# A change to a kernel

A Trainium2 kernel in Tile for eight cores. Each change is traced through the code before it is run; then its result is given, and at the end why.

## The inputs

From the reference program:

~~~python
kernel_name = 'mk_recurrent_d1_jaxref_r8_1856e0'
~~~

The reference program's inputs, by name, type and shape, before any split over the cores:

~~~text
L0_attn_x: bfloat16 [2, 1024, 512]
L0_attn_w_qkv: bfloat16 [1536, 512]
L0_attn_b_qkv: bfloat16 [1536]
L0_attn_w_out: bfloat16 [512, 512]
L0_attn_b_out: bfloat16 [512]
L0_ffn_w_gate: bfloat16 [8, 170, 64]
L0_ffn_w_up: bfloat16 [8, 170, 64]
L0_ffn_w_down: bfloat16 [8, 64, 170]
~~~

## The kernel

This version passes the check below.

~~~python
import numpy as np
import ml_dtypes
import concourse.bass as bass
import concourse.tile as tile
from concourse import mybir
from concourse.masks import make_identity
BF = mybir.dt.bfloat16
F32 = mybir.dt.float32
AF = mybir.ActivationFunctionType
ALU = mybir.AluOpType
AX = mybir.AxisListType
def input_shard_spec():
    return {"L0_attn_x": ("core_a", None, None)}
def _oct_struct():
    triples = [(1, 2, 3), (1, 4, 5), (1, 7, 6), (2, 4, 6), (2, 5, 7), (3, 4, 7), (3, 6, 5)]
    s = np.zeros((8, 8, 8), np.int64)
    s[0, 0, 0] = 1
    for i in range(1, 8):
        s[0, i, i] = 1
        s[i, 0, i] = 1
        s[i, i, 0] = -1
    for a, b, c in triples:
        for x, y, z in ((a, b, c), (b, c, a), (c, a, b)):
            s[x, y, z] = 1
            s[y, x, z] = -1
    return s
OCT = _oct_struct()
def _sign(i, k):
    return int(OCT[i ^ k, i, k])
def _tables():
    bf = ml_dtypes.bfloat16
    pos = np.arange(1024, dtype=np.float64)
    kal = np.zeros((4, 5, 4, 2, 1024), np.float32)
    qal = np.zeros((4, 5, 4, 2, 1024), np.float32)
    for r in range(4):
        for g in range(2):
            for j in range(4):
                v = (2.0 ** (-(8 * r + 2 * j + g + 1) / 4.0)) * pos
                a1 = v.astype(bf).astype(np.float64)
                a2 = (v - a1).astype(bf).astype(np.float64)
                a3 = (v - a1 - a2).astype(bf).astype(np.float64)
                kal[r, 0, j, g] = 1.0
                kal[r, 1, j, g] = a1
                kal[r, 2, j, g] = a2
                kal[r, 3, j, g] = a3
                kal[r, 4, j, g] = 1.0
                qal[r, 1:4, j, g] = 1.0
                qal[r, 4, j, g] = -v
    signs = np.zeros((128, 4), np.float32)
    for v, (s0, s1) in enumerate(((1, 1), (1, -1), (-1, 1), (-1, -1))):
        signs[:64, v] = s0
        signs[64:, v] = s1
    mk = np.zeros((128, 2, 128), np.float32)
    for p in range(128):
        mk[p, 0, p + 1 :] = -1e30
        mk[p, 1, :p] = -1e30
    return kal.astype(bf), qal.astype(bf), signs, mk.astype(bf)
VAR = {(1, 1): 0, (1, -1): 1, (-1, 1): 2, (-1, -1): 3}
def kernel(tc, ins, outs):
    nc = tc.nc
    x = ins["L0_attn_x"]
    wqkv = ins["L0_attn_w_qkv"]
    bqkv = ins["L0_attn_b_qkv"]
    wout = ins["L0_attn_w_out"]
    bout = ins["L0_attn_b_out"]
    wg, wu, wd = ins["L0_ffn_w_gate"], ins["L0_ffn_w_up"], ins["L0_ffn_w_down"]
    out = outs[0]
    kal_np, qal_np, signs_np, mk_np = _tables()
    t_kal = nc.inline_tensor(kal_np, name="t_kal")
    t_qal = nc.inline_tensor(qal_np, name="t_qal")
    t_signs = nc.inline_tensor(signs_np, name="t_signs")
    t_mk = nc.inline_tensor(mk_np, name="t_mk")
    groups = [list(range(8))]
    with (
        tc.sbuf_pool(name="const", bufs=1) as cp,
        tc.sbuf_pool(name="work", bufs=2) as wp,
        tc.sbuf_pool(name="pexp", bufs=6) as pp,
        tc.psum_pool(name="ps_s", bufs=3) as ps_s,
        tc.psum_pool(name="ps_st", bufs=2) as ps_st,
        tc.psum_pool(name="ps_o", bufs=1) as ps_o,
        tc.psum_pool(name="ps_m", bufs=2) as ps_m,
    ):
        pid = nc.sync.partition_id()
        r4 = pid % 4
        gpid = nc.gpsimd.partition_id()
        gr4 = gpid % 4
        tb4 = nc.tensor.partition_id() // 4 * 4
        xt = cp.tile([128, 8, 512], BF, name="xt")
        xv = x[0].rearrange("(t p) d -> p t d", p=128)
        nc.sync.dma_start(out=xt[:, 0:2], in_=xv[:, 0:2])
        nc.scalar.dma_start(out=xt[:, 2:4], in_=xv[:, 2:4])
        wq3 = cp.tile([128, 3, 512], BF, name="wq3")
        nc.sync.dma_start(
            out=wq3[:], in_=wqkv.rearrange("(k r) c -> r k c", k=3)[bass.ds(r4 * 128, 128)]
        )
        nc.scalar.dma_start(out=xt[:, 4:6], in_=xv[:, 4:6])
        nc.scalar.dma_start(out=xt[:, 6:8], in_=xv[:, 6:8])
        b3 = cp.tile([128, 3, 1], BF, name="b3")
        nc.sync.dma_start(
            out=b3[:], in_=bqkv.rearrange("(k r o) -> r k o", k=3, o=1)[bass.ds(r4 * 128, 128)]
        )
        mk = cp.tile([128, 2, 128], BF, name="mk")
        nc.sync.dma_start(out=mk[:], in_=t_mk[:])
        ident = cp.tile([128, 128], BF, name="ident")
        eps = cp.tile([128, 1], F32, name="eps")
        nc.gpsimd.memset(eps[:], 1e-5)
        warm = cp.tile([128, 1], F32, name="warm")
        nc.scalar.activation(warm[:], eps[:], AF.Sqrt)
        make_identity(nc, ident[:])
        kaug = cp.tile([128, 2, 1024], BF, name="kaug")
        nc.gpsimd.memset(kaug[:].rearrange("p g q -> p (g q)").bitcast(F32), 0.0)
        qp = cp.tile([128, 2, 4, 1024], BF, name="qp")
        nc.gpsimd.memset(qp[:].rearrange("p g j q -> p (g j q)").bitcast(F32), 0.0)
        nc.gpsimd.dma_start(
            out=kaug[0:20], in_=t_kal[bass.ds(gr4, 1)].rearrange("o r j g q -> (o r j) g q")
        )
        for j in range(4):
            nc.gpsimd.dma_start(
                out=qp[j : 17 + j : 4, :, j],
                in_=t_qal[bass.ds(gr4, 1)].rearrange("o r j g q -> (o r) j g q")[:, j],
            )
        wgu = cp.tile([85, 2, 2, 8, 64], BF, name="wgu")
        for m, w in enumerate((wg, wu)):
            for h in range(2):
                nc.scalar.dma_start(out=wgu[:, m, h], in_=w.rearrange("j (h p) d -> h p j d", h=2)[h])
        wdn = cp.tile([128, 4, 170], BF, name="wdn")
        nc.scalar.dma_start(out=wdn[:], in_=wd.rearrange("(t j) d o -> (j d) t o", j=2))
        signs = cp.tile([128, 4], F32, name="signs")
        nc.sync.dma_start(out=signs[:], in_=t_signs[:])
        wo = cp.tile([128, 4, 512], BF, name="wo")
        nc.sync.dma_start(out=wo[:], in_=wout.rearrange("(t p) c -> p t c", p=128))
        xo = cp.tile([128, 2, 512], BF, name="xo")
        for h in range(2):
            nc.sync.dma_start(out=xo[:, h], in_=x[0, bass.ds(512 * h + r4 * 128, 128), :])
        bo = cp.tile([128, 512], BF, name="bo")
        nc.gpsimd.memset(bo[:].bitcast(F32), 0.0)
        nc.sync.dma_start(out=bo[0:1, :], in_=bout.rearrange("(o c) -> o c", o=1))
        ones_f = cp.tile([128, 128], F32, name="ones_f")
        nc.gpsimd.memset(ones_f[:], 1.0)
        ones_r = cp.tile([128, 128], BF, name="ones_r")
        nc.gpsimd.memset(ones_r[:], 0.0)
        nc.gpsimd.memset(ones_r[0:1, :], 1.0)
        mt = cp.tile([128, 8, 2, 128], BF, name="mt")
        nc.gpsimd.memset(mt[:].rearrange("p t g c -> p (t g c)").bitcast(F32), 0.0)
        vv = cp.tile([128, 8, 8, 18], BF, name="vv")
        nc.gpsimd.memset(vv[:, :, :, 16:18], 1.0)
        zeros = cp.tile([128, 128], BF, name="zeros")
        nc.gpsimd.memset(zeros[:], 0.0)
        bias = cp.tile([128, 3], F32, name="bias")
        def st_tile(shape, dt):
            return ps_st.tile(shape, dt, name="st", tag="st")
        def s_tile(shape, dt):
            return ps_s.tile(shape, dt, name="s", tag="s")
        def m_tile(shape, dt):
            return ps_m.tile(shape, dt, name="m", tag="m")
        rr = [0]
        def h_tile(shape, dt):
            rr[0] ^= 1
            return (s_tile if rr[0] else st_tile)(shape, dt)
        mv = cp.tile([128, 8, 2], F32, name="mv")
        rstd = cp.tile([128, 8], F32, name="rstd")
        nmr = cp.tile([128, 8], F32, name="nmr")
        xn = cp.tile([128, 8, 512], BF, name="xn")
        xnT = cp.tile([128, 4, 1024], BF, name="xnT")
        xoT = cp.tile([128, 4, 4, 256], BF, name="xoT")
        def ln(ts, eng):
            for t in ts:
                st6 = wp.tile([128, 6], F32, name="st6", tag="st6", bufs=4)
                nc.vector.bn_stats(out=st6[:], in_=xt[:, t])
                nc.vector.bn_aggr(out=mv[:, t], in_=st6[:])
            a, b = ts[0], ts[-1] + 1
            sd = wp.tile([128, b - a], F32, name="sd", tag="sd")
            nc.scalar.activation(sd[:], mv[:, a:b, 1], AF.Sqrt, bias=eps[:])
            nc.vector.reciprocal(rstd[:, a:b], sd[:])
            nc.vector.scalar_tensor_tensor(
                out=nmr[:, a:b], in0=mv[:, a:b, 0], scalar=-1.0, in1=rstd[:, a:b], op0=ALU.mult, op1=ALU.mult
            )
            for t in ts:
                eng.tensor_scalar(
                    xn[:, t], xt[:, t], rstd[:, t : t + 1], nmr[:, t : t + 1], op0=ALU.mult, op1=ALU.add
                )
        def xT(t):
            ps = s_tile([128, 2, 4, 128], BF)
            for u in range(2):
                for c in range(4):
                    nc.tensor.transpose(ps[:, u, c], xn[:, t + u, 128 * c : 128 * c + 128], ident[:])
            return ps
        wqkT = cp.tile([128, 2, 4, 128], BF, name="wqkT")
        wvT = cp.tile([128, 4, 128], BF, name="wvT")
        perm = ident[:].rearrange("p (j g d) -> p g d j", j=4, g=2)
        for kind in (1, 0):
            ps = h_tile([128, 4, 128], F32)
            for c in range(4):
                nc.tensor.matmul(
                    ps[:, c].rearrange("p (g d j) -> p g d j", g=2, j=4), wq3[:, kind, 128 * c : 128 * c + 128], perm,
                    start=True, stop=True,
                )
            nc.scalar.copy(wqkT[:, kind], ps[:])
        permc = cp.tile([128, 128], BF, name="permc")
        nc.vector.tensor_copy(permc[:].rearrange("p (g d j) -> p g d j", g=2, j=4), perm)
        ps = h_tile([128, 2], F32)
        nc.tensor.matmul(ps[:], permc[:], b3[:, 0:2].rearrange("p k o -> p (k o)"), start=True, stop=True)
        nc.scalar.copy(bias[:, 0:2], ps[:])
        nc.gpsimd.tensor_copy(bias[:, 2:3], b3[:, 2])
        ps = h_tile([128, 4, 128], BF)
        for c in range(4):
            nc.tensor.transpose(ps[:, c], wq3[:, 2, 128 * c : 128 * c + 128], ident[:])
        nc.scalar.copy(wvT[:], ps[:])
        qd = cp.tile([128, 2, 1024], BF, name="qd")
        def proj(hf):
            cs = slice(512 * hf, 512 * hf + 512)
            for kind in (1, 0):
                ps = h_tile([128, 512], F32)
                for c in range(4):
                    nc.tensor.matmul(ps[:], wqkT[:, kind, c], xnT[:, c, cs], start=(c == 0), stop=(c == 3))
                for g in range(2):
                    gs = slice(64 * g, 64 * g + 64)
                    if kind == 1:
                        nc.scalar.activation(kaug[64:128, g, cs], ps[gs], AF.Identity, bias=bias[gs, 1:2])
                    else:
                        nc.vector.tensor_scalar(
                            qd[64:128, g, cs], ps[gs], bias[gs, 0:1], 0.25, op0=ALU.add, op1=ALU.mult
                        )
            for j in range(4):
                eng = (nc.sync, nc.gpsimd, nc.scalar, nc.sync)[j]
                eng.dma_start(out=qp[64 + j : 128 : 4, :, j, cs], in_=qd[64 + j : 128 : 4, :, cs])
            ps = h_tile([128, 4, 128], F32)
            for u in range(4):
                t = 4 * hf + u
                for c in range(4):
                    nc.tensor.matmul(
                        ps[:, u], xnT[:, c, 128 * t : 128 * t + 128], wvT[:, c], start=(c == 0), stop=(c == 3)
                    )
            nc.scalar.copy(
                vv[:, 4 * hf : 4 * hf + 4, :, 0:16], ps[:].rearrange("p u (h d) -> p u h d", h=8)
            )
        def turn(t, eng):
            ps = xT(t)
            eng(xnT[:, :, 128 * t : 128 * t + 256].rearrange("p c (u q) -> p u c q", u=2), ps[:])
        def own_dma(hf):
            nc.sync.dma_start(
                out=xoT[:, :, 0, 128 * hf : 128 * hf + 128], in_=xnT[:, :, bass.ds(512 * hf + r4 * 128, 128)]
            )
        sums = cp.tile([128, 3], F32, name="sums")
        nc.gpsimd.memset(sums[:], 0.0)
        junk = cp.tile([128, 1024], BF, name="junk")
        mean = cp.tile([128, 3], F32, name="mean")
        thr = cp.tile([128, 3], F32, name="thr")
        nthr = cp.tile([128, 3], F32, name="nthr")
        prod = cp.tile([128, 2], F32, name="prod")
        zhalf = prod[:, 1:2]
        tgu = cp.tile([85, 2, 2, 512], BF, name="tgu")
        wgu_f = wgu[:].rearrange("p m h j d -> p m h (j d)")
        tdn = cp.tile([128, 4, 170], BF, name="tdn")
        tT = cp.tile([128, 4, 2, 2, 170], BF, name="tT")
        aD = cp.tile([85, 2, 4, 512], BF, name="aD")
        woT = cp.tile([128, 4, 512], BF, name="woT")
        def ternary(dst, src, m, np_):
            tmp = wp.tile(list(src.shape), BF, name="tern", tag="tern")
            nc.vector.tensor_scalar(tmp[:], src, nthr[0:np_, m : m + 1], None, op0=ALU.is_lt)
            nc.vector.scalar_tensor_tensor(
                out=dst, in0=src, scalar=thr[0:np_, m : m + 1], in1=tmp[:], op0=ALU.is_gt, op1=ALU.subtract
            )
        def absums():
            for m in range(2):
                nc.scalar.activation(
                    junk[0:85], wgu[:, m].rearrange("p h j d -> p (h j d)"), AF.Abs, accum_out=sums[0:85, m : m + 1]
                )
            nc.scalar.activation(
                junk[:, 0:680], wdn[:].rearrange("p t o -> p (t o)"), AF.Abs, accum_out=sums[:, 2:3]
            )
        def scales():
            ps = m_tile([128, 3], F32)
            nc.tensor.matmul(ps[:], ones_f[:], sums[:], start=True, stop=True)
            nc.vector.tensor_scalar(mean[:], ps[:], 1.0 / 87040.0, None, op0=ALU.mult)
            nc.vector.tensor_scalar(thr[:], mean[:], 0.5, None, op0=ALU.mult)
            nc.vector.tensor_scalar(nthr[:], mean[:], -0.5, None, op0=ALU.mult)
            nc.vector.tensor_mul(prod[:, 0:1], mean[:, 0:1], mean[:, 1:2])
            nc.vector.scalar_tensor_tensor(
                out=prod[:, 1:2], in0=prod[:, 0:1], scalar=0.25, in1=mean[:, 2:3], op0=ALU.mult, op1=ALU.mult
            )
            for m in range(2):
                ternary(tgu[:, m], wgu_f[:, m], m, 85)
            ternary(tdn[:], wdn[:], 2, 128)
        def prep():
            for v in range(1, 4):
                nc.gpsimd.tensor_scalar(
                    xoT[:, :, v], xoT[:, :, 0], signs[:, v : v + 1], 1.0, op0=ALU.mult, op1=ALU.mult
                )
            for m in range(2):
                ps = m_tile([128, 4, 2, 86], BF)
                for jp in range(4):
                    for h in range(2):
                        nc.tensor.transpose(
                            ps[:, jp, h, 0:85], tgu[:, m, h, 128 * jp : 128 * jp + 128], ident[0:85, 0:85]
                        )
                nc.vector.tensor_copy(
                    tT[:, :, 0, m].rearrange("p j (h o) -> p j h o", h=2), ps[:, :, :, 0:85]
                )
                yield
            nc.sync.dma_start(out=tT[0:64, :, 1], in_=tT[64:128, :, 0])
            nc.sync.dma_start(out=tT[64:128, :, 1], in_=tT[0:64, :, 0])
            for c2 in range(2):
                ps = m_tile([128, 2, 4, 128], BF)
                for u in range(2):
                    c = 2 * c2 + u
                    for t in range(4):
                        nc.tensor.transpose(ps[:, u, t], wo[:, t, 128 * c : 128 * c + 128], ident[:])
                psf = ps[:].rearrange("p u t c -> p u (t c)")
                (nc.vector.tensor_copy if c2 == 0 else nc.scalar.copy)(woT[:, 2 * c2 : 2 * c2 + 2], psf)
                yield
            ps = m_tile([85, 2, 4, 128], BF)
            for h in range(2):
                for t in range(4):
                    nc.tensor.transpose(ps[:, h, t], tdn[:, t, 85 * h : 85 * h + 85], ident[:])
            psf = ps[:].rearrange("p h t c -> p h (t c)")
            nc.vector.tensor_copy(aD[:, :, 0], psf)
            nc.scalar.mul(aD[:, :, 1], psf, -1.0)
            nc.gpsimd.tensor_copy(aD[:, :, 2:4], aD[:, :, 0:2])
            yield
        ln([0, 1], nc.vector)
        turn(0, nc.vector.tensor_copy)
        ln([2, 3], nc.vector)
        turn(2, nc.scalar.copy)
        absums()
        proj(0)
        own_dma(0)
        ln([4, 5], nc.vector)
        ln([6, 7], nc.vector)
        nc.scalar.activation(warm[:], eps[:], AF.Exp)
        scales()
        turn(4, nc.vector.tensor_copy)
        turn(6, nc.scalar.copy)
        proj(1)
        own_dma(1)
        gout = cp.tile([128, 2, 512], F32, name="gout")
        hbs = [cp.tile([128, 8, 170], BF, name=f"hb{t}") for t in range(2)]
        hTs = [cp.tile([85, 16, 128], BF, name=f"hT{t}") for t in range(2)]
        def gate(tt, k):
            ps = m_tile([128, 2, 170], F32)
            for c in range(4):
                J = (2 * c) ^ k
                v = VAR[(_sign(2 * c, k), _sign(2 * c + 1, k))]
                nc.tensor.matmul(
                    ps[:], xoT[:, c, v, 128 * tt : 128 * tt + 128], tT[:, J // 2, J % 2],
                    start=(c == 0), stop=(c == 3),
                )
            th = wp.tile([128, 170], F32, name="th", tag="th")
            nc.scalar.activation(th[:], ps[:, 0], AF.Tanh, scale=thr[:, 0:1])
            gu = wp.tile([128, 2, 170], F32, name="gu", tag="gu")
            nc.scalar.copy(gu[:], ps[:])
            pr = wp.tile([128, 170], F32, name="pr", tag="pr")
            nc.gpsimd.tensor_mul(pr[:], gu[:, 0], gu[:, 1])
            pt_ = wp.tile([128, 170], F32, name="pt_", tag="pt_")
            nc.gpsimd.tensor_mul(pt_[:], pr[:], th[:])
            nc.gpsimd.tensor_add(hbs[tt][:, k], pt_[:], pr[:])
        def hturn(tt, q):
            ps = m_tile([85, 8, 128], BF)
            for u in range(8):
                nc.tensor.transpose(
                    ps[:, u], hbs[tt][:].rearrange("p k (h o) -> p (k h) o", h=2)[:, 8 * q + u], ident[:]
                )
            nc.vector.tensor_copy(hTs[tt][:, 8 * q : 8 * q + 8], ps[:])
        def down(tt, kk):
            ps = m_tile([128, 128], F32)
            n = 0
            for i in range(8):
                k0, k1 = 2 * kk, 2 * kk + 1
                j0, j1 = i ^ k0, i ^ k1
                b0 = j0 + (0 if _sign(i, k0) > 0 else 8)
                b1 = j1 + (0 if _sign(i, k1) > 0 else 8)
                while b1 < b0:
                    b1 += 16
                for h in range(2):
                    rhs = aD[:, h].rearrange("p s c -> p (s c)")
                    step = b1 - b0
                    rhs = rhs.rearrange("p (b d) -> p b d", d=64)[:, b0 : b1 + 1 : step]
                    nc.tensor.matmul(
                        ps[:].rearrange("p (a d) -> p a d", a=2), hTs[tt][:, 2 * i + h], rhs,
                        start=(n == 0), stop=(n == 15),
                    )
                    n += 1
            tz = wp.tile([128, 128], F32, name="tz", tag="tz")
            nc.scalar.activation(tz[:], ps[:], AF.Tanh, scale=zhalf)
            zc = wp.tile([128, 128], F32, name="zc", tag="zc")
            nc.scalar.mul(zc[:], ps[:], zhalf)
            nc.gpsimd.tensor_mul(tz[:], tz[:], zc[:])
            nc.gpsimd.tensor_add(gout[:, tt, 128 * kk : 128 * kk + 128], tz[:], zc[:])
        def ffn_pieces():
            A, B = 1, 0
            P = [(gate, A, k) for k in range(5)] + [(hturn, A, 0)] + [(gate, A, k) for k in range(5, 8)]
            P += [(gate, B, 0), (hturn, A, 1), (gate, B, 1)]
            P += [(down, A, 0), (gate, B, 2), (down, A, 1), (gate, B, 3), (down, A, 2), (gate, B, 4), (down, A, 3)]
            P += [(hturn, B, 0), (gate, B, 5), (gate, B, 6), (gate, B, 7)]
            P += [None, (hturn, B, 1), (down, B, 0), (down, B, 1), (down, B, 2), (down, B, 3)]
            return P
        osend = [cp.tile([128, 8, 128], BF, name=f"osend{h}") for h in range(2)]
        orecv = [cp.tile([128, 8, 128], BF, name=f"orecv{h}") for h in range(2)]
        def max_pieces(c):
            return [(u, ch, j) for u in range(2) for ch in range(1 if c < 2 else 2) for j in range(4)]
        def s_width(c, u, ch):
            return min(128 * (2 * c + u + 1) - 512 * ch, 512)
        def s_piece(c, g, u, ch, j):
            qt = 2 * c + u
            n = s_width(c, u, ch)
            ps = s_tile([128, 512], F32)
            nc.tensor.matmul(
                ps[:, 0:n], qp[:, g, j, 128 * qt : 128 * qt + 128], kaug[:, g, 512 * ch : 512 * ch + n],
                start=True, stop=128 * qt - 512 * ch >= n, skip_group_check=True,
            )
            return ps
        def s_mask(c, u, ch, ps):
            diag = 128 * (2 * c + u) - 512 * ch
            if diag < 512:
                nc.tensor.matmul(
                    ps[:, diag : diag + 128], ident[:], mk[:, 0], start=False, stop=True, skip_group_check=True
                )
        pms = {}
        def s_max(c, g, u, ch, j, ps):
            n = s_width(c, u, ch)
            qt = 2 * c + u
            if c < 2:
                nc.vector.tensor_reduce(
                    out=mt[:, qt, g, j : j + 1], in_=ps[:, 0:n], axis=AX.X, op=ALU.max, negate=True
                )
                return
            if (c, g) not in pms:
                pms[c, g] = wp.tile([128, 2, 4, 2], F32, name="pm", tag="pm")
            nc.vector.tensor_reduce(
                out=pms[c, g][:, u, j, ch : ch + 1], in_=ps[:, 0:n], axis=AX.X, op=ALU.max
            )
        def max_combine(c, g):
            if c >= 2:
                nc.vector.tensor_reduce(
                    out=mt[:, 2 * c : 2 * c + 2, g, 0:4],
                    in_=pms[c, g][:], axis=AX.X, op=ALU.max, negate=True,
                )
        def max_post(c, g):
            ps = m_tile([128, 2, 128], BF)
            for u in range(2):
                nc.tensor.transpose(ps[:, u], mt[:, 2 * c + u, g], ident[:])
            mr = wp.tile([4, 256], BF, name="mr", tag="mr")
            nc.vector.tensor_copy(mr[:], ps[0:4].rearrange("p u q -> p (u q)"))
            for j in range(4):
                eng = nc.sync if j % 2 == 0 else nc.gpsimd
                eng.dma_start(out=qp[j : j + 1, g, j, 256 * c : 256 * c + 256], in_=mr[j : j + 1])
        def st_unit(c, g, j, kp):
            ps = st_tile([128, 512], F32)
            for kk in range(2):
                kb = 2 * kp + kk
                q0 = 256 * c + (128 if (kp == c and kk == 1) else 0)
                n = 256 * (c + 1) - q0
                nc.tensor.matmul(
                    ps[:, 256 * kk : 256 * kk + n], kaug[:, g, 128 * kb : 128 * kb + 128],
                    qp[:, g, j, q0 : q0 + n], start=(kk == 0), stop=(kp < c), skip_group_check=True,
                )
            return ps
        def st_exp(c, g, j, kp, ps):
            w = 512 if kp < c else 384
            if kp == c:
                for kk in range(2):
                    nc.tensor.matmul(
                        ps[:, 256 * kk : 256 * kk + 128], ident[:], mk[:, 1], start=False, stop=True,
                        skip_group_check=True,
                    )
            pt = pp.tile([128, 512], BF, name="pt", tag="pt")
            nc.scalar.activation(pt[:, 0:w], ps[:, 0:w], AF.Exp)
            return pt
        def pv(c, g, j, kp, pt, ops):
            for kk in range(2):
                kb = 2 * kp + kk
                for u in range(1 if (kp == c and kk == 1) else 0, 2):
                    col = 256 * kk + (0 if (kp == c and kk == 1) else 128 * u)
                    nc.tensor.matmul(
                        ops[:, u, 2 * j + g, 0:17], pt[:, col : col + 128], vv[:, kb, 2 * j + g, 0:17],
                        start=False, stop=False, skip_group_check=True,
                    )
        def norm_chunk(c, ops):
            rc = wp.tile([128, 2, 8, 1], F32, name="rc", tag="rc")
            nc.vector.reciprocal(rc[:], ops[:, :, :, 16:17])
            on = wp.tile([128, 2, 8, 16], BF, name="on", tag="on")
            nc.vector.tensor_mul(on[:], ops[:, :, :, 0:16], rc[:].to_broadcast([128, 2, 8, 16]))
            return on
        def send_chunk(c, on):
            h, s = c // 2, 2 * (c % 2)
            ps = m_tile([128, 2, 128], BF)
            for u in range(2):
                nc.tensor.transpose(ps[:, u], on[:, u].rearrange("p h d -> p (h d)"), ident[:])
            nc.vector.tensor_scalar(osend[h][:, s : s + 2], ps[:], bias[:, 2:3], None, op0=ALU.add)
            nc.scalar.activation(osend[h][:, s + 4 : s + 6], ps[:], AF.Identity, bias=bias[:, 2:3])
        def exchange_half(h):
            with tc.collective(replica_groups=groups, shared_outs=[orecv[h][:]], sems=1) as cc:
                (recv,) = cc.sems
                inc = cc.remote_dma_broadcast_einops(
                    orecv[h][:], osend[h][:], remote_sem=recv, rearrange="R p S f -> S p R f"
                )
                cc.wait_inc(recv, inc, acquire=[orecv[h][:]])
        def finish_half(h, parts):
            n = 512 // parts
            for i in range(parts):
                cs = slice(n * i, n * i + n)
                ps = m_tile([128, n], F32)
                nc.tensor.matmul(ps[:], ones_r[:], bo[:, cs], start=True, stop=False)
                for R in range(4):
                    nc.tensor.matmul(
                        ps[:], orecv[h][:, bass.ds(tb4 + R, 1)].rearrange("p o f -> p (o f)"), woT[:, R, cs],
                        start=False, stop=(R == 3),
                    )
                sg = wp.tile([128, n], F32, name="sg", tag="sg")
                nc.vector.tensor_mul(sg[:], ps[:], gout[:, h, cs])
                yo = cp.tile([128, n], BF, name=f"yown{h}{i}")
                ya = cp.tile([128, 8, n], BF, name=f"yall{h}{i}")
                nc.vector.tensor_add(yo[:], sg[:], xo[:, h, cs])
                with tc.collective(replica_groups=groups, shared_outs=[ya[:]], sems=1) as cc:
                    (recv,) = cc.sems
                    inc = cc.remote_dma_broadcast_einops(ya[:], yo[:], remote_sem=recv, repeat="R p f -> S p R f")
                    cc.wait_inc(recv, inc, acquire=[ya[:]])
                for b in range(2):
                    eng = nc.sync if b == 0 else nc.scalar
                    eng.dma_start(
                        out=out[b, 512 * h : 512 * h + 512, cs].rearrange("(r p) d -> p r d", p=128),
                        in_=ya[:, 4 * b : 4 * b + 4],
                    )
        def fill_gen():
            yield from prep()
            for p in ffn_pieces():
                if p is not None:
                    p[0](*p[1:])
                yield
        order = (0, 2, 3, 1)
        steps = [(c, g) for c in order for g in range(2)]
        units = [(c, g, j, kp) for c, g in steps for kp in range(c + 1) for j in range(4)]
        pieces = [(c, g) + p for c, g in steps for p in max_pieces(c)]
        cum_u, cum_p = [0], [0]
        for c, g in steps:
            cum_u.append(cum_u[-1] + 4 * (c + 1))
            cum_p.append(cum_p[-1] + len(max_pieces(c)))
        LEAD = 3
        marks = [(max(cum_u[n] - LEAD, 0), cum_p[n + 1]) for n in range(len(steps))]
        n_piece = 0
        def piece_target(i):
            prev = (0, cum_p[1])
            for a, p in marks[1:]:
                if i < a:
                    return prev[1] + -(-(p - prev[1]) * (i - prev[0] + 1) // (a - prev[0]))
                prev = (a, p)
            return prev[1]
        def run_pieces(upto):
            nonlocal_piece = state["piece"]
            while nonlocal_piece < upto:
                c, g, u, ch, j = pieces[nonlocal_piece]
                ps = s_piece(c, g, u, ch, j)
                s_mask(c, u, ch, ps)
                s_max(c, g, u, ch, j, ps)
                if (u, ch, j) == max_pieces(c)[-1]:
                    max_combine(c, g)
                    max_post(c, g)
                nonlocal_piece += 1
            state["piece"] = nonlocal_piece
        state = {"piece": 0, "filled": 0}
        run_pieces(cum_p[1])
        fill = fill_gen()
        n_fill = 36
        opss = {}
        pend, sends = [], []
        def do_pv(c, g, j, kp, pt):
            if c not in opss:
                opss[c] = ps_o.tile([128, 2, 8, 17], F32, name="ops", tag="ops")
                nc.tensor.matmul(
                    opss[c][:].rearrange("p a b d -> p (a b d)"), zeros[:], bo[:, 0:272], start=True, stop=False,
                    skip_group_check=True,
                )
            pv(c, g, j, kp, pt, opss[c])
            if (g, j, kp) == (1, 3, c):
                sends.append((c, norm_chunk(c, opss[c])))
        def do_send():
            c, on = sends.pop(0)
            send_chunk(c, on)
            if c == 3:
                exchange_half(1)
            if c == 1:
                exchange_half(0)
        def unit_step(i, un):
            pt = st_exp(*un, st_unit(*un))
            run_pieces(piece_target(i))
            while sends:
                do_send()
            while pend:
                u, p = pend.pop(0)
                do_pv(*u, p)
            pend.append((un, pt))
            want = 2 * (i + 1) if i < 8 else 16 + (i - 7) * 20 // 50
            while state["filled"] < min(want, n_fill):
                next(fill, None)
                state["filled"] += 1
            if i == len(units) - 5:
                finish_half(1, 1)
        n_auto = len(units) - 14
        for i, un in enumerate(units[:n_auto]):
            unit_step(i, un)
        manual = tc.manual_schedule(engines={mybir.EngineType.PE})
        manual.__enter__()
        for i, un in enumerate(units[n_auto:]):
            unit_step(n_auto + i, un)
        for u, p in pend:
            do_pv(*u, p)
        while sends:
            do_send()
        finish_half(0, 2)
        manual.__exit__(None, None, None)
~~~

## The check

Each version is built for the chip and then run in the instruction-level simulator with its race detector on. The run must end, and the outputs must be finite and agree with the reference within bounds. A version can fail by a data race, a semaphore race, a deadlock, NaN or inf, wrong values, a read of memory that it has not written, or a refusal by the build. The simulator fills memory that was never written with NaN and refuses most reads of bytes that still belong to an earlier tile. Tile gives a tile its slot at its first write; tiles of one tag take their slots in the order in which the code first writes them, while other ready work may be reordered; a deadlock over slots is found when the kernel is built. The race detector takes semaphore waits and drains, with what follows from them, as order. Queue order serves between TensorE's matmuls and transposes, except in the row-tile case below; on another engine it does not order a compute instruction's write after an earlier compute instruction's read, whatever the distance. It also counts as data races, when nothing orders them, two engines on one PSUM bank and 32-partition quadrant, reads included; two matmuls from different row tiles of one tiling mode into one bank and quadrant; and two Pool instructions in which different Q7 cores both read or both write the same 16 partitions, the cores being counted from each operand's start partition. A wait on an engine's compute instruction covers its earlier compute instructions. Most reads of SBUF or PSUM bytes last written under another tensor's name are refused, padding included.

## Change 1, to the kernel above

~~~diff
--- before.py
+++ after.py
@@ -127,14 +127,6 @@
         nc.scalar.dma_start(out=wdn[:], in_=wd.rearrange("(t j) d o -> (j d) t o", j=2))
         signs = cp.tile([128, 4], F32, name="signs")
         nc.sync.dma_start(out=signs[:], in_=t_signs[:])
-        wo = cp.tile([128, 4, 512], BF, name="wo")
-        nc.sync.dma_start(out=wo[:], in_=wout.rearrange("(t p) c -> p t c", p=128))
-        xo = cp.tile([128, 2, 512], BF, name="xo")
-        for h in range(2):
-            nc.sync.dma_start(out=xo[:, h], in_=x[0, bass.ds(512 * h + r4 * 128, 128), :])
-        bo = cp.tile([128, 512], BF, name="bo")
-        nc.gpsimd.memset(bo[:].bitcast(F32), 0.0)
-        nc.sync.dma_start(out=bo[0:1, :], in_=bout.rearrange("(o c) -> o c", o=1))
         ones_f = cp.tile([128, 128], F32, name="ones_f")
         nc.gpsimd.memset(ones_f[:], 1.0)
         ones_r = cp.tile([128, 128], BF, name="ones_r")
@@ -325,9 +317,17 @@
         absums()
         proj(0)
         own_dma(0)
+        wo = cp.tile([128, 4, 512], BF, name="wo")
+        nc.sync.dma_start(out=wo[:], in_=wout.rearrange("(t p) c -> p t c", p=128))
+        xo = cp.tile([128, 2, 512], BF, name="xo")
+        for h in range(2):
+            nc.sync.dma_start(out=xo[:, h], in_=x[0, bass.ds(512 * h + r4 * 128, 128), :])
+        bo = cp.tile([128, 512], BF, name="bo")
+        nc.gpsimd.memset(bo[:].bitcast(F32), 0.0)
+        nc.sync.dma_start(out=bo[0:1, :], in_=bout.rearrange("(o c) -> o c", o=1))
         ln([4, 5], nc.vector)
         ln([6, 7], nc.vector)
-        nc.scalar.activation(warm[:], eps[:], AF.Exp)
+        nc.scalar.activation(warm[:], rstd[:, 7:8], AF.Exp)
         scales()
         turn(4, nc.vector.tensor_copy)
         turn(6, nc.scalar.copy)
@@ -442,8 +442,7 @@
             mr = wp.tile([4, 256], BF, name="mr", tag="mr")
             nc.vector.tensor_copy(mr[:], ps[0:4].rearrange("p u q -> p (u q)"))
             for j in range(4):
-                eng = nc.sync if j % 2 == 0 else nc.gpsimd
-                eng.dma_start(out=qp[j : j + 1, g, j, 256 * c : 256 * c + 256], in_=mr[j : j + 1])
+                nc.sync.dma_start(out=qp[j : j + 1, g, j, 256 * c : 256 * c + 256], in_=mr[j : j + 1])
         def st_unit(c, g, j, kp):
             ps = st_tile([128, 512], F32)
             for kk in range(2):
@@ -535,7 +534,7 @@
         for c, g in steps:
             cum_u.append(cum_u[-1] + 4 * (c + 1))
             cum_p.append(cum_p[-1] + len(max_pieces(c)))
-        LEAD = 3
+        LEAD = 6
         marks = [(max(cum_u[n] - LEAD, 0), cum_p[n + 1]) for n in range(len(steps))]
         n_piece = 0
         def piece_target(i):
@@ -593,7 +592,7 @@
             while state["filled"] < min(want, n_fill):
                 next(fill, None)
                 state["filled"] += 1
-            if i == len(units) - 5:
+            if i == len(units) - 8:
                 finish_half(1, 1)
         n_auto = len(units) - 14
         for i, un in enumerate(units[:n_auto]):
~~~

### Trace

1. The hunks in order.
 - The `wo`, `xo` and `bo` tiles, with their loads and memset, move from before `ones_f` to after `own_dma(0)`; names, shapes and pool stay.
 - `warm` now takes Exp of `rstd[:, 7:8]` instead of `eps[:]`.
 - All four `mr` row copies into `qp` go on `nc.sync`.
 - `LEAD` goes from 3 to 6, which changes `marks`, `piece_target` and the interleaving of tags s, m, pm, mr.
 - `finish_half(1, 1)` is called at `len(units) - 8`.

2. Does anything read `wo`, `xo` or `bo` before their new place? `wo` is read in `prep`, `xo` in `finish_half`, `bo` in `do_pv` and `finish_half`. These are closures first called after `run_pieces(cum_p[1])`, far below the new lines. The code from `ln([0, 1])` to `own_dma(0)` names none of them. `do_pv` reads all 128 rows of `bo[:, 0:272]`; `nc.gpsimd.memset(bo[:].bitcast(F32), 0.0)` still precedes the row-0 DMA and covers 256 words, which is 512 bf16. The overlap of memset and DMA is a write after write that Tile tracks. Names are unique in a bufs=1 pool, so the space sum is unchanged.

3. Who writes `rstd[:, 7:8]`? `ln([6, 7])` has a=6, b=8 and runs `nc.vector.reciprocal(rstd[:, a:b], sd[:])` on the line above. The operand is [128,1] F32 in SBUF, legal for ScalarE, and Tile adds the Vector-to-Scalar wait. The value is 1/sqrt(var+1e-5); for ordinary rows it is near 1, and `warm` is never read. Nothing reaches an output.

4. `mr` copies: source `mr[j : j + 1]`, 256 bf16; destination row j of `qp[:, g, j]`. There is no cast or accumulate, so an HWDGE queue is legal. The Trainium skill says that DMAs on one queue are not ordered in completion; here the four destinations are disjoint, and readers (`st_unit`) as well as the reuse of `mr` take Tile's waits on each DMA. The queue change needs no ordering of its own.

5. `LEAD = 6`. Units per step are 4(c+1) for c = 0,0,2,2,3,3,1,1, so `cum_u` = 0,4,8,20,32,48,64,72,80. Pieces are 8,8,16,16,16,16,8,8, so `cum_p` = 0,8,16,32,48,64,80,88,96. The marks are (0,8),(0,16),(2,32),(14,48),(26,64),(42,80),(58,88),(66,96).
 Two marks share a = 0: is there a division by zero? At i=0, `i < 0` is false, so prev becomes (0,16). Then a=2 gives 16 + ceil(16·1/2) = 24. At i=1 the target is 32. The divisor is `a - prev[0]` only where i < a and i ≥ prev[0], hence positive.

6. Are maxima in `qp` before the units that use them? Step 1 starts at unit 4 and its pieces are done at i=0. Step 2 starts at 8, done at i=1. Step 5 starts at 48, done at i=41. Step 7 starts at 72, done at i=65. All come earlier in code than `st_unit`. Could an early `max_post` disturb a score piece? It writes rows j at columns of its own (c, g) after the last piece of that (c, g), and other pieces read other columns or the other g. So scores still see a zero max row.

7. Slots under the denser pieces. At i=0 sixteen s tiles follow each other, each written and reduced before the next but two takes its slot. A pm tile for (2,0) is combined at i=1, before (2,1) begins at i=2; two slots suffice. m tiles are each evacuated by code next to their writes. No tile waits on one first written later. PSUM banks remain 3+2+1+2 = 8.

8. `finish_half(1, 1)` now runs at i = 72. Is `orecv[1]` filled by then in code order? The last c=3 unit is 63; its `do_pv` comes at i=64 and appends to `sends`; `do_send` at i=65 calls `exchange_half(1)`. The c=2 part was written into `osend[1]` near i=33. Is `gout[:, 1]` complete? Fill has 5 + 29 = 34 yields; `want` reaches 36 at i=57, so `down` of tt=1 is written. `xo` and `woT` are earlier too.

9. PE is in manual order from i=66. At i=72 its matmuls wait for the exchange, whose feeding transposes were issued at i=65 on every core alike; no peer's send sits behind that wait. The collectives keep their order: exchange 1, ya of half 1, exchange 0, ya of half 0 twice. Step 7's `max_post` now falls at i=65, before the manual part, and so does not queue behind the wait. No cycle appears.

10. Weighing: the riskiest access is the read of `orecv[1]` three units earlier, closed by `cc.wait_inc(recv, inc, acquire=[orecv[h][:]])` reached at i=65. The scheduling changes stay inside dependencies that Tile tracks. The forecast is a pass, with leftover risk in the builder's handling of the altered schedule.

Verdict before the run: it passes the check (chance of passing: 92 in 100).

### Result

The version passed the check.

## Why change 1 passed

A near version read memory that it had not written, or went out of bounds:

~~~text
concourse.bass_interp.WorkerFailure: Worker process crashed during simulation: 1 (exit code 1), 2 (exit code 1), 3 (exit code 1), 4 (exit code 1), 5 (exit code 1), 6 (exit code 1), 7 (exit code 1), 8 (exit code 1)
Worker 1 raised ValueError: qp_143: access pattern [[9216, 4], [1, 256]] at element offset 0, with 2-byte elements, spans bytes [0, 55808) of each partition, counted from the tensor's first byte there, but the tensor's bytes there are [0, 16384). On trn2 a run past the end does not wrap into the next partition: it lands on whatever is allocated after the tensor in the same one. Keep the access inside the tensor, or allocate one tensor that covers the whole range
[cut]
~~~

From that version to this one:

~~~diff
--- before.py
+++ after.py
@@ -436,8 +436,4 @@
                     in_=pms[c, g][:], axis=AX.X, op=ALU.max, negate=True,
                 )
-        def diag_rows(g, c):
-            ap = qp[0:4, g, 0, 256 * c : 256 * c + 256]
-            (step, n), cols = ap.ap
-            return bass.AP(ap.tensor, ap.offset, [(step + 1024, n), cols])
         def max_post(c, g):
             ps = m_tile([128, 2, 128], BF)
@@ -446,5 +442,6 @@
             mr = wp.tile([4, 256], BF, name="mr", tag="mr")
             nc.vector.tensor_copy(mr[:], ps[0:4].rearrange("p u q -> p (u q)"))
-            nc.sync.dma_start(out=diag_rows(g, c), in_=mr[:])
+            for j in range(4):
+                nc.sync.dma_start(out=qp[j : j + 1, g, j, 256 * c : 256 * c + 256], in_=mr[j : j + 1])
         def st_unit(c, g, j, kp):
             ps = st_tile([128, 512], F32)
~~~

The place where the change could most easily have broken is the write of the `mr` rows into `qp`: row j must land on partition j, in slab j, so the wanted path moves along partition and column together. The version that passes keeps four DMAs, `nc.sync.dma_start(out=qp[j : j + 1, g, j, 256 * c : 256 * c + 256], in_=mr[j : j + 1])`. Each destination names one partition and 256 contiguous elements. The furthest, g=1, j=3, c=3, ends at element 4096 + 3072 + 768 + 256 = 8192, exactly the 16384 bytes of a `qp` row.

The near version replaced them with one DMA through `diag_rows`, whose leading step was `step + 1024`, that is 8192 + 1024 = 9216. The message prints `[[9216, 4], [1, 256]]` and counts the span as (3 × 9216 + 256) × 2 = 55808 bytes in one partition, against 16384.

The deciding rule comes from the message: a run past the end stays in the same partition. The Trainium skill's DMA rules say the same of a pattern that leaves its tensor. Its rule that dim 0 steps exactly one row is stated for compute engines. The near version on a chip: not run.

Moving all four copies to `nc.sync` needs no queue order: the destinations are disjoint and Tile supplies the waits.

The trace in hindsight. Step 4 decided it, taking the destination as "row j of `qp[:, g, j]`", one partition per DMA; it did not work out the byte bound. Recounted: 80 units, marks ending (58,88), (66,96), targets 24 and 32 at i=0 and i=1, 5 + 29 = 34 yields, `want` 36 at i=57, `finish_half(1, 1)` at 72 instead of 75. The pass settles, for the simulator, the doubts over the `LEAD` of 6, the earlier call of `finish_half(1, 1)` and the moved loads. `cc.wait_inc` itself holds no engine; the later reads of `orecv[1]` carry the wait, as step 9 assumed for the matmuls.

To carry over. When copies into an SBUF tile that shift column with partition are merged or split, check that each DMA destination stays inside the tile's bytes per partition; in the simulator a leading step such as `step + 1024`, larger than one row, does not make a diagonal.
